# A change to a kernel

A Trainium2 kernel in Tile for eight cores. Each change is traced through the code before it is run; then its result is given, and at the end why.

## The inputs

From the reference program:

~~~python
kernel_name = 'mk_conv_preact_d2_conv_nhwc512_b660c7'
def setup_float32(seed: int = 0):
    np.random.seed(seed)
    _w = jnp.asarray
    def _rec_inputs():
        import jax
        import jax.numpy as jnp
        _gk = jax.random.key(0)
        x = -0.0002928 + 1 * jax.random.normal(jax.random.fold_in(_gk, 1), (8, 32, 32, 512), jnp.float32)
        return x
    x = _rec_inputs()
    def _L0_conv_setup():
        import jax, jax.numpy as jnp
        import numpy as np
        DIM = 512
        HEAD_DIM = 32
        NUM_HEADS = DIM // HEAD_DIM
        SCALE = HEAD_DIM ** (-0.5)
        key = jax.random.key(0)
        k1, k2, k3 = jax.random.split(key, 3)
        B, H, W, C = (8, 32, 32, DIM)
        x = jax.random.normal(k1, (B, H, W, C), dtype=jnp.float32)
        w_qkv = jax.random.normal(k2, (C, 3 * C), dtype=jnp.float32) * C ** (-0.5)
        w_proj = jax.random.normal(k3, (C, C), dtype=jnp.float32) * C ** (-0.5)
        b_proj = jnp.zeros((C,), dtype=jnp.float32)
        return {'x': x, 'w_qkv': w_qkv, 'w_proj': w_proj, 'b_proj': b_proj}
    _L0_conv_all = _L0_conv_setup()
    _L0_conv_in = {k: v for k, v in _L0_conv_all.items() if k in ('w_qkv', 'w_proj', 'b_proj', )}
    del _L0_conv_all
    def _L1_conv_setup():
        import jax, jax.numpy as jnp
        import numpy as np
        NUM_HEADS = 4
        KEY_DIM = 128
        def rel_to_abs(rel):
            B, heads, L, ww, dim = rel.shape
            flat = rel.reshape(B, heads, L, ww * (2 * ww - 1))[:, :, :, ww - 1:-1]
            return flat.reshape(B, heads, L, ww, 2 * (ww - 1))[..., :ww]
        def relative_logits(pos_q, pos_emb_w, pos_emb_h):
            q_w = jnp.transpose(pos_q, (0, 3, 1, 2, 4))
            rel_w = jnp.einsum('bhxyd,dr->bhxyr', q_w, pos_emb_w)
            rel_w = rel_to_abs(rel_w)
            q_h = jnp.transpose(pos_q, (0, 3, 2, 1, 4))
            rel_h = jnp.einsum('bhyxd,dr->bhyxr', q_h, pos_emb_h)
            rel_h = rel_to_abs(rel_h)
            rel_h = jnp.transpose(rel_h, (0, 1, 3, 2, 4))
            return rel_w[:, :, :, :, None, :] + rel_h[:, :, :, :, :, None]
        key = jax.random.key(0)
        ks = jax.random.split(key, 7)
        B, H, W, C = (8, 32, 32, 512)
        emb = NUM_HEADS * KEY_DIM
        stddev = KEY_DIM ** (-0.5)
        return {'x': jax.random.normal(ks[0], (B, H, W, C), jnp.float32), 'Wq': jax.random.normal(ks[1], (C, emb), jnp.float32) * 0.02, 'Wk': jax.random.normal(ks[2], (C, emb), jnp.float32) * 0.02, 'Wv': jax.random.normal(ks[3], (C, emb), jnp.float32) * 0.02, 'Wo': jax.random.normal(ks[4], (emb, emb), jnp.float32) * 0.02, 'pos_emb_w': jax.random.normal(ks[5], (KEY_DIM, 2 * W - 1), jnp.float32) * stddev, 'pos_emb_h': jax.random.normal(ks[6], (KEY_DIM, 2 * H - 1), jnp.float32) * stddev}
    _L1_conv_all = _L1_conv_setup()
    _L1_conv_in = {k: v for k, v in _L1_conv_all.items() if k in ('Wq', 'Wk', 'Wv', 'Wo', 'pos_emb_w', 'pos_emb_h', )}
    del _L1_conv_all
    return {
        "x": x,
        "L0_conv_w_qkv": _L0_conv_in["w_qkv"],
        "L0_conv_w_proj": _L0_conv_in["w_proj"],
        "L0_conv_b_proj": _L0_conv_in["b_proj"],
        "L1_conv_Wq": _L1_conv_in["Wq"],
        "L1_conv_Wk": _L1_conv_in["Wk"],
        "L1_conv_Wv": _L1_conv_in["Wv"],
        "L1_conv_Wo": _L1_conv_in["Wo"],
        "L1_conv_pos_emb_w": _L1_conv_in["pos_emb_w"],
        "L1_conv_pos_emb_h": _L1_conv_in["pos_emb_h"],
    }
def setup_inputs():
    return {k: jnp.asarray(v).astype(jnp.bfloat16) for k, v in setup_float32(0).items()}
~~~

## The kernel

This version passes the check below.

~~~python
import numpy as np
from concourse import mybir
import concourse.bass as bass
from concourse.libnrt import PhysicalAddress, get_dma_mask_from_physical, logical_to_physical_core_id
BF = mybir.dt.bfloat16
F32 = mybir.dt.float32
ACTF = mybir.ActivationFunctionType
ALU = mybir.AluOpType
SYNC = mybir.DependencyInfo(mybir.DependencyClass.Sync, mybir.DependencyReason.DATA)
NOSYNC = mybir.DependencyInfo(mybir.DependencyClass.NoSync, mybir.DependencyReason.DATA)
P = 128
NT = 1024
C = 512
CT = 4
KT = 8
HD0 = 32
NH0 = 16
NH1 = 4
SOLO = 9
CHUNKS = [(0, 256), (256, 256), (512, 256), (768, 128), (896, 128)]
def input_shard_spec():
    return {"x": (("core_a", "core_b", "hbm"), None, None, None)}
def kernel(tc, ins, outs):
    nc = tc.nc
    out = outs[0]
    V, A, G, T = nc.vector, nc.scalar, nc.gpsimd, nc.tensor
    grp_np = np.kron(np.eye(8), np.ones((16, 16))).astype(np.float32) / (16.0 * NT)
    with (
        tc.tile_pool(name="const", bufs=1) as cp,
        tc.tile_pool(name="big", bufs=1) as bp,
        tc.tile_pool(name="work", bufs=2) as wp,
        tc.tile_pool(name="pt", bufs=4) as ptp,
        tc.tile_pool(name="qk", bufs=3) as qkp,
    ):
        xv = ins["x"].rearrange("o x y c -> (o x y) c").rearrange("(t p) c -> p t c", p=P)
        x_nat = bp.tile([P, KT, C], BF, name="x_nat", tag="A")
        for t in range(0, KT, 2):
            eng = nc.sync if t % 4 == 0 else nc.scalar
            eng.dma_start(out=x_nat[:, t : t + 2, :], in_=xv[:, t : t + 2, :])
        ident = cp.tile([P, P], BF, name="ident")
        identf = cp.tile([P, P], F32, name="identf")
        grp = cp.tile([P, P], F32, name="grp")
        idram = nc.inline_tensor(np.eye(P, dtype=np.float32), name="ident_tab")
        gdram = nc.inline_tensor(grp_np, name="grp_tab")
        nc.scalar.dma_start(out=identf[:], in_=idram[:, :])
        wqkv0 = bp.tile([P, CT, 3 * C], BF, name="wqkv0")
        wv0 = ins["L0_conv_w_qkv"].rearrange("(c p) n -> p c n", p=P)
        nc.sync.dma_start(out=wqkv0[:, :, 0:C], in_=wv0[:, :, 0:C])
        nc.sync.dma_start(out=grp[:], in_=gdram[:, :])
        nc.sync.dma_start(out=wqkv0[:, :, C : 2 * C], in_=wv0[:, :, C : 2 * C])
        nc.sync.dma_start(out=wqkv0[:, :, 2 * C :], in_=wv0[:, :, 2 * C :])
        def load_w(name, key):
            t = bp.tile([P, CT, C], BF, name=name)
            nc.sync.dma_start(out=t[:], in_=ins[key].rearrange("(c p) n -> p c n", p=P))
            return t
        wp0 = load_w("wp0", "L0_conv_w_proj")
        bpj_b = cp.tile([P, CT], BF, name="bpj_b")
        nc.sync.dma_start(out=bpj_b[:], in_=ins["L0_conv_b_proj"].rearrange("(c p) -> p c", p=P))
        wq1 = load_w("wq1", "L1_conv_Wq")
        wk1 = load_w("wk1", "L1_conv_Wk")
        wv1 = load_w("wv1", "L1_conv_Wv")
        wo1 = load_w("wo1", "L1_conv_Wo")
        posw = cp.tile([P, 63], BF, name="posw")
        posh = cp.tile([P, 63], BF, name="posh")
        nc.sync.dma_start(out=posw[:], in_=ins["L1_conv_pos_emb_w"][:, :])
        nc.sync.dma_start(out=posh[:], in_=ins["L1_conv_pos_emb_h"][:, :])
        ones = cp.tile([P, 1], BF, name="ones")
        V.memset(ones[:], 1.0)
        warm = cp.tile([P, 512], BF, name="warm")
        V.memset(warm[:], 0.0)
        tbl = cp.tile([P, 1], BF, name="tbl")
        A.activation(tbl[:], ones[:], ACTF.Exp)
        mhalf = cp.tile([P, CT], F32, name="mhalf")
        V.memset(mhalf[:], -0.5)
        v0 = bp.tile([P, KT, NH0, HD0 + 1], BF, name="v0", tag="v")
        G.memset(v0[:, :, :, HD0 : HD0 + 1], 1.0)
        esel = cp.tile([P, NT], BF, name="esel")
        G.memset(esel[:], 0.0)
        def norm_coeffs(pg):
            pv = pg.rearrange("p (c s) -> p c s", s=2)
            gm = wp.tile([P, CT, 2], F32, name="gn_gm")
            V.tensor_copy(gm[:], pv)
            m2 = wp.tile([P, CT], F32, name="gn_m2")
            V.tensor_tensor(m2[:], pv[:, :, 0], gm[:, :, 0], ALU.mult)
            var = wp.tile([P, CT], F32, name="gn_var")
            V.scalar_tensor_tensor(var[:], pv[:, :, 1], 1e-5, m2[:], ALU.add, ALU.subtract)
            rs = wp.tile([P, CT], F32, name="gn_rs")
            G.tensor_tensor(rs[:], var[:], mhalf[:], ALU.pow)
            nb = wp.tile([P, CT], F32, name="gn_nb")
            V.scalar_tensor_tensor(nb[:], gm[:, :, 0], -1.0, rs[:], ALU.mult, ALU.mult)
            return gm, rs, nb
        def norm_apply(eng, dst, src, gm, rs, nb, c):
            if eng == "v":
                V.tensor_scalar(dst, src, gm[:, c, 0:1], rs[:, c : c + 1], ALU.subtract, ALU.mult)
            else:
                A.activation(dst, src, ACTF.Identity, bias=nb[:, c : c + 1], scale=rs[:, c : c + 1])
        def evac(eng, dst, src, scale=None):
            if eng == "v":
                if scale is None:
                    V.tensor_copy(dst, src)
                else:
                    V.tensor_scalar(dst, src, scale, None, ALU.mult)
            else:
                A.activation(dst, src, ACTF.Copy, bias=0.0, scale=1.0 if scale is None else scale)
        scale0 = float(HD0) ** -0.5
        with (
            tc.tile_pool(name="ps_sc", bufs=2, space=bass.MemoryType.PSUM) as ps_sc,
            tc.tile_pool(name="ps_av", bufs=1, space=bass.MemoryType.PSUM) as ps_av,
            tc.tile_pool(name="ps_ms", bufs=1, space=bass.MemoryType.PSUM) as ps_ms,
        ):
            def sc_tile(dt=F32, cols=1536):
                return ps_sc.tile([P, cols], dt, name="sc")
            def av_tile(dt=F32, cols=512):
                return ps_av.tile([P, cols], dt, name="av")
            def ms_tile(dt=F32, cols=512):
                return ps_ms.tile([P, cols], dt, name="ms")
            last_pe = [None]
            def in_order(inst):
                if last_pe[0] is not None:
                    tc.add_manual_dep(inst.ins, last_pe[0].ins.name, NOSYNC, reason="PE order")
                last_pe[0] = inst
                return inst
            def mmul(*args, **kwargs):
                return in_order(T.matmul(*args, **kwargs))
            def mtrans(*args, **kwargs):
                return in_order(T.transpose(*args, **kwargs))
            wtile = sc_tile()
            for i in range(8):
                mmul(wtile[:, 0:512], lhsT=warm[:, 0:P], rhs=warm[:], start=True, stop=True)
            st1 = wp.tile([P, CT, 2], F32, name="st1")
            gram = av_tile()
            sums = ms_tile()
            for t in range(KT):
                for c in range(CT):
                    xb = x_nat[:, t, c * P : (c + 1) * P]
                    mmul(
                        gram[:, c * P : (c + 1) * P],
                        lhsT=xb,
                        rhs=xb,
                        start=(t == 0 and c == 0),
                        stop=(t == KT - 1 and c == CT - 1),
                        skip_group_check=True,
                    )
                    mmul(
                        sums[:, c : c + 1],
                        lhsT=xb,
                        rhs=ones[:],
                        start=(t == 0 and c == 0),
                        stop=(t == KT - 1 and c == CT - 1),
                        skip_group_check=True,
                    )
            V.tensor_copy(ident[:], identf[:])
            for c in range(CT):
                junk = wp.tile([P, 512], BF, name="junk")
                V.scalar_tensor_tensor(
                    junk[:, 0:P],
                    gram[:, c * P : (c + 1) * P],
                    1.0,
                    identf[:],
                    ALU.mult,
                    ALU.mult,
                    accum_out=st1[:, c, 1:2],
                )
            V.tensor_copy(st1[:, :, 0], sums[:, 0:CT])
            tpa, tpb = sc_tile(BF, 3072), sc_tile(BF, 3072)
            tps = [tpa[:, 0:NT], tpa[:, NT : 2 * NT], tpa[:, 2 * NT : 3 * NT], tpb[:, 0:NT]]
            for hf in range(2):
                for t in range(hf * 4, hf * 4 + 4):
                    for c in range(CT):
                        mtrans(
                            tps[c][:, t * P : (t + 1) * P],
                            x_nat[:, t, c * P : (c + 1) * P],
                            ident[:],
                        )
            pg = ms_tile()
            mmul(pg[:, 0:8], lhsT=grp[:], rhs=st1[:].rearrange("p c s -> p (c s)"), start=True, stop=True)
            for _ in range(11):
                mmul(gram[:], lhsT=warm[:, 0:P], rhs=warm[:], start=True, stop=True)
            gm1, rs1, nb1 = norm_coeffs(pg[:, 0:8])
            xg = bp.tile([P, CT, NT], BF, name="xg", tag="xg")
            for hf in range(2):
                for c in range(CT):
                    sl = slice(hf * 512, (hf + 1) * 512)
                    norm_apply("vvva"[c], xg[:, c, sl], tps[c][:, sl], gm1, rs1, nb1, c)
            attn0 = bp.tile([P, KT, C], BF, name="attn0", tag="B")
            attnT0 = bp.tile([P, CT, NT], BF, name="attnT0", tag="attnT0")
            x1T = bp.tile([P, CT, NT], BF, name="x1T")
            qk = {}
            done = set()
            def qk_part(j, which, hf, pm, eng="v"):
                col0 = (0 if which == "q" else C) + j * P
                for c in range(CT):
                    mmul(
                        pm[:, 0:512],
                        lhsT=wqkv0[:, c, col0 : col0 + P],
                        rhs=xg[:, c, hf * 512 : (hf + 1) * 512],
                        start=(c == 0),
                        stop=(c == CT - 1),
                    )
                    if c == 1:
                        yield 1024
                evac(eng, qk[j][which][:, hf * 512 : (hf + 1) * 512], pm[:, 0:512])
                done.add((which, j, hf))
                yield 1024
            def v_part(j, g, pm):
                for i in range(4):
                    t = g * 4 + i
                    for c in range(CT):
                        mmul(
                            pm[:, i * P : (i + 1) * P],
                            lhsT=xg[:, c, t * P : (t + 1) * P],
                            rhs=wqkv0[:, c, 2 * C + j * P : 2 * C + (j + 1) * P],
                            start=(c == 0),
                            stop=(c == CT - 1),
                        )
                    if i == 1:
                        yield 1024
                V.tensor_copy(
                    v0[:, g * 4 : (g + 1) * 4, 4 * j : 4 * j + 4, 0:HD0],
                    pm[:].rearrange("p (t h d) -> p t h d", t=4, d=HD0),
                )
                done.add(("v", j, g))
                yield 1024
            def alloc_qk(j):
                qk[j] = {
                    "q": qkp.tile([P, NT], BF, name="q0"),
                    "k": qkp.tile([P, NT], BF, name="k0"),
                }
            def qkv0(j, first):
                if not first:
                    alloc_qk(j)
                    yield from qk_part(j, "q", 0, ms_tile())
                    yield from qk_part(j, "k", 0, ms_tile())
                    yield from qk_part(j, "k", 1, ms_tile())
                    yield from v_part(j, 0, ms_tile())
                yield from v_part(j, 1, ms_tile())
                yield from qk_part(j, "q", 1, ms_tile())
            def transposes0(j, q0, qn):
                pt = ms_tile(BF, 512)
                for t in range(qn // P):
                    mtrans(pt[:, t * P : (t + 1) * P], attn0[:, q0 // P + t, j * P : (j + 1) * P], ident[:])
                evac("v", attnT0[:, j, q0 : q0 + qn], pt[:, 0:qn])
            def transposes_gen(j, q0, qn):
                yield 0
                transposes0(j, q0, qn)
                yield qn
            x1a = None
            def partial_proj(hf):
                nonlocal x1a
                if hf == 0:
                    x1a = bp.tile([P, CT, NT], BF, name="x1a", tag="xg")
                sl = slice(hf * 512, (hf + 1) * 512)
                for m in range(CT):
                    pm = ms_tile()
                    for i in range(4):
                        mmul(
                            pm[:, i * P : (i + 1) * P],
                            lhsT=x_nat[:, hf * 4 + i, m * P : (m + 1) * P],
                            rhs=ident[:],
                            start=(i == 0),
                            stop=False,
                            skip_group_check=True,
                        )
                    yield 512
                    for j in range(2):
                        mmul(
                            pm[:],
                            lhsT=wp0[:, j, m * P : (m + 1) * P],
                            rhs=attnT0[:, j, sl],
                            start=False,
                            stop=(j == 1),
                            skip_group_check=True,
                        )
                    V.tensor_scalar(x1a[:, m, sl], pm[:], bpj[:, m : m + 1], None, ALU.add)
                    yield 1024
            st2 = []
            def finish_m(st, q0, qn, m, pm, on_act):
                sl = slice(q0, q0 + qn)
                for j in (2, 3):
                    mmul(
                        pm,
                        lhsT=wp0[:, j, m * P : (m + 1) * P],
                        rhs=attnT0[:, j, sl],
                        start=(j == 2),
                        stop=(j == 3 and not on_act),
                        skip_group_check=True,
                    )
                if on_act:
                    mmul(pm, lhsT=ident[:], rhs=x1a[:, m, sl], start=False, stop=True, skip_group_check=True)
                    A.activation(x1T[:, m, sl], pm, ACTF.Identity, accum_out=st[:, m, 0:1])
                    junk = wp.tile([P, 512], BF, name="junka")
                    A.activation(junk[:, 0:qn], pm, ACTF.Square, accum_out=st[:, m, 1:2])
                else:
                    V.scalar_tensor_tensor(
                        x1T[:, m, sl], pm, 0.0, x1a[:, m, sl], ALU.add, ALU.add, accum_out=st[:, m, 0:1]
                    )
                    junk = wp.tile([P, 512], BF, name="junk")
                    V.scalar_tensor_tensor(
                        junk[:, 0:qn], x1T[:, m, sl], 1.0, x1T[:, m, sl], ALU.mult, ALU.mult, accum_out=st[:, m, 1:2]
                    )
            def new_st():
                st2.append(wp.tile([P, CT, 2], F32, name=f"st2_{len(st2)}"))
                return st2[-1]
            def finish(q0, qn):
                st = new_st()
                g = 512 // qn
                for m0 in range(0, CT, g):
                    pm = ms_tile()
                    for e in range(g):
                        finish_m(st, q0, qn, m0 + e, pm[:, e * qn : (e + 1) * qn], False)
                    yield 1024
            def finish_last(q0, qn):
                st = new_st()
                pa, pb = sc_tile(), sc_tile()
                for m in range(CT):
                    pm = (pa if m < 2 else pb)[:, (m % 2) * 512 : (m % 2) * 512 + qn]
                    finish_m(st, q0, qn, m, pm, m >= 2)
            units = []
            for heads in ((0, 1, 2), (3, 4, 5), (6, 7, 8), (SOLO,), (10, 11, 12), (13, 14, 15)):
                for q0, qn in ((0, 512), (512, 256), (768, 256)) if heads[0] == 13 else ((0, 512), (512, 512)):
                    nk = 512 // qn
                    if len(heads) == 3:
                        us = [
                            [(b * 512 + e * qn, h, kt + e) for e in range(nk) for b, h in enumerate(heads)]
                            for kt in range(0, KT, nk)
                        ]
                    else:
                        us = [[(b * 512, SOLO, kt) for b, kt in enumerate(r)] for r in ((0, 1, 2), (3, 4, 5), (6, 7))]
                    for n, u in enumerate(us):
                        units.append((heads, q0, qn, u, n == 0, n == len(us) - 1))
            NU = len(units)
            sct, pts = {}, {}
            fillers = []
            def filler():
                while fillers:
                    try:
                        return next(fillers[0])
                    except StopIteration:
                        fillers.pop(0)
                return 0
            def need(key):
                while key not in done:
                    assert fillers
                    filler()
            def fill(i):
                heads, q0, qn, u, _, _ = units[i]
                for _, h, kt in u:
                    need(("q", h // 4, q0 // 512))
                    need(("k", h // 4, kt // 4))
                sc = sc_tile()
                for col, h, kt in u:
                    if h == SOLO:
                        r0, kk, qq = 32 * (col // 512), solo["k"], solo["q"]
                    else:
                        r0, kk, qq = 32 * (h % 4), qk[h // 4]["k"], qk[h // 4]["q"]
                    mmul(
                        sc[:, col : col + qn],
                        lhsT=kk[r0 : r0 + 32, kt * P : (kt + 1) * P],
                        rhs=qq[r0 : r0 + 32, q0 : q0 + qn],
                        start=True,
                        stop=True,
                    )
                sct[i] = sc
            def exps(i):
                n = units[i][2] * len(units[i][3])
                pt = ptp.tile([P, 1536], BF, name="pt")
                A.activation(pt[:, 0:n], sct.pop(i)[:, 0:n], ACTF.Exp, scale=scale0)
                pts[i] = pt
            avcur = [None]
            def avs(i):
                heads, q0, qn, u, is_first, is_last = units[i]
                nh, nt = len(heads), qn // P
                for _, h, kt in u:
                    need(("v", h // 4, kt // 4))
                if is_first:
                    avcur[0] = av_tile()
                avv = avcur[0][:, 0 : nh * nt * 33].rearrange("p (h t d) -> p h t d", h=nh, t=nt)
                pt = pts.pop(i)
                for b, (col, h, kt) in enumerate(u):
                    for t in range(nt):
                        mmul(
                            avv[:, h - heads[0], t, :],
                            lhsT=pt[:, col + t * P : col + (t + 1) * P],
                            rhs=v0[:, kt, h, :],
                            start=(is_first and b == 0 and t == 0),
                            stop=(is_last and b == len(u) - 1 and t == nt - 1),
                            skip_group_check=True,
                        )
                if is_last:
                    rc = wp.tile([P, 3, 4, 1], F32, name="rc0")
                    V.reciprocal(rc[:, 0:nh, 0:nt], avv[:, :, :, HD0 : HD0 + 1])
                    V.tensor_tensor(
                        attn0[:, q0 // P : q0 // P + nt, heads[0] * 32 : (heads[0] + nh) * 32].rearrange(
                            "p t (h d) -> p h t d", h=nh
                        ),
                        avv[:, :, :, 0:HD0],
                        rc[:, 0:nh, 0:nt].to_broadcast([P, nh, nt, HD0]),
                        ALU.mult,
                    )
                    if (heads, q0) in after:
                        fillers.extend(after[(heads, q0)]())
            def keep_clock(n):
                for _ in range(n):
                    mmul(
                        avcur[0][:, 396:512],
                        lhsT=warm[:, 0:P],
                        rhs=warm[:, 0:116],
                        start=False,
                        stop=False,
                        skip_group_check=True,
                    )
            T3, T4, T5 = (6, 7, 8), (10, 11, 12), (13, 14, 15)
            after = {
                ((3, 4, 5), 0): lambda: [transposes_gen(0, 0, 512)],
                ((3, 4, 5), 512): lambda: [transposes_gen(0, 512, 512)],
                (T3, 0): lambda: [transposes_gen(1, 0, 512)],
                (T3, 512): lambda: [transposes_gen(1, 512, 512), partial_proj(0), partial_proj(1)],
                (T4, 0): lambda: [transposes_gen(2, 0, 512)],
                (T4, 512): lambda: [transposes_gen(2, 512, 512)],
                (T5, 0): lambda: [transposes_gen(3, 0, 512), finish(0, 512)],
                (T5, 512): lambda: [transposes_gen(3, 512, 256), finish(512, 256)],
            }
            solo = {}
            def copy_solo():
                r0 = 32 * (SOLO % 4)
                for w in "qk":
                    solo[w] = wp.tile([P, NT], BF, name="solo_" + w)
                    for g in range(3):
                        nc.sync.dma_start(
                            out=solo[w][32 * g : 32 * g + 32, :], in_=qk[SOLO // 4][w][r0 : r0 + 32, :]
                        )
            alloc_qk(0)
            pq, pk = ms_tile(), av_tile()
            for c in range(CT):
                for col0, pm in ((0, pq), (C, pk)):
                    mmul(
                        pm[:],
                        lhsT=wqkv0[:, c, col0 : col0 + P],
                        rhs=xg[:, c, 0:512],
                        start=(c == 0),
                        stop=(c == CT - 1),
                    )
            evac("a", qk[0]["q"][:, 0:512], pq[:])
            evac("v", qk[0]["k"][:, 0:512], pk[:])
            done.update({("q", 0, 0), ("k", 0, 0)})
            fillers.append(qkv0(0, True))
            fillers.append(qkv0(1, False))
            fillers.append(qkv0(2, False))
            credit = 0.0
            fill(0)
            bpj = cp.tile([P, CT], F32, name="bpj")
            V.tensor_copy(bpj[:], bpj_b[:])
            for i in range(NU):
                heads = units[i][0]
                exps(i)
                if i + 1 < NU:
                    fill(i + 1)
                if i == 40:
                    copy_solo()
                if heads == (3, 4, 5) and units[i][4] and units[i][1] == 512:
                    fillers.append(qkv0(3, False))
                if i == 0:
                    for gen in (v_part(0, 0, av_tile()), qk_part(0, "k", 1, ms_tile())):
                        for _ in gen:
                            pass
                    continue
                lead = units[i - 1][4]
                if not lead:
                    avs(i - 1)
                credit += 0.9 if i < 54 else 1.0
                cols = 0
                if credit >= 1.0:
                    credit -= 1.0
                    cols = filler()
                if lead:
                    avs(i - 1)
                if cols < 800:
                    keep_clock((812 - cols) // 116)
                if i == 20:
                    for r0, ax in ((0, 1), (32, 2)):
                        cpy = V.tensor_copy(
                            esel[r0 : r0 + 32, :].rearrange("p (a b) -> p a b", b=32),
                            ident[r0 : r0 + 32, r0 : r0 + 32].unsqueeze(ax).to_broadcast([32, 32, 32]),
                        )
                        tc.add_manual_dep(cpy.ins, last_pe[0].ins.name, SYNC, reason="not in the start-up")
            avs(NU - 1)
            while fillers:
                filler()
            keep_clock(6)
            transposes0(3, 768, 256)
            keep_clock(4)
            finish_last(768, 256)
            keep_clock(12)
            pg2 = ms_tile()
            for n, st in enumerate(st2):
                mmul(
                    pg2[:, 0:8],
                    lhsT=grp[:],
                    rhs=st[:].rearrange("p c s -> p (c s)"),
                    start=(n == 0),
                    stop=(n == len(st2) - 1),
                )
            keep_clock(16)
            gm2, rs2, nb2 = norm_coeffs(pg2[:, 0:8])
        xg2 = bp.tile([P, CT, NT], BF, name="xg2", tag="A")
        for hf in range(2):
            for c in range(CT):
                sl = slice(hf * 512, (hf + 1) * 512)
                norm_apply("vvva"[c], xg2[:, c, sl], x1T[:, c, sl], gm2, rs2, nb2, c)
        with (
            tc.tile_pool(name="ps_sc1", bufs=3, space=bass.MemoryType.PSUM) as ps_sc,
            tc.tile_pool(name="ps_av1", bufs=1, space=bass.MemoryType.PSUM) as ps_av,
            tc.tile_pool(name="ps_ms1", bufs=1, space=bass.MemoryType.PSUM) as ps_ms,
        ):
            def sc_tile(dt=F32, cols=1024):
                return ps_sc.tile([P, cols], dt, name="sc1")
            def ms_tile(dt=F32, cols=512):
                return ps_ms.tile([P, cols], dt, name="ms1")
            scale1 = float(P) ** -0.5
            q1 = bp.tile([P, NH1, NT], BF, name="q1", tag="attnT0")
            k1 = bp.tile([P, NH1, NT], BF, name="k1", tag="xg")
            v1 = bp.tile([P, KT, NH1, P + 1], BF, name="v1", tag="v")
            G.memset(v1[:, :, :, P : P + 1], 1.0)
            relT = bp.tile([P, NH1, NT], BF, name="relT", tag="B")
            G.memset(relT[64:128], 0.0)
            turn = [0]
            def evac_turn(dst, src, scale=None):
                evac("va"[turn[0] % 2], dst, src, scale)
                turn[0] += 1
            def proj1(dst, w, h, scale=None):
                pm = sc_tile()
                for hf in range(2):
                    for c in range(CT):
                        T.matmul(
                            pm[:, hf * 512 : (hf + 1) * 512],
                            lhsT=w[:, c, h * P : (h + 1) * P],
                            rhs=xg2[:, c, hf * 512 : (hf + 1) * 512],
                            start=(c == 0),
                            stop=(c == CT - 1),
                        )
                evac_turn(dst, pm[:], scale)
            for h in range(NH1):
                proj1(q1[:, h, :], wq1, h, scale1)
            q1v = q1[:].rearrange("p h (x y) -> p h x y", y=32)
            rv = relT[:].rearrange("p h (x y) -> p h x y", y=32)
            for g in range(4):
                gs = slice(g * 8, (g + 1) * 8)
                proj1(k1[:, g, :], wk1, g)
                pw = sc_tile()
                pv = pw[:].rearrange("p (g h s) -> p g h s", g=8, h=4)
                for i in range(8):
                    s = g * 8 + i
                    T.matmul(pv[0:32, i], lhsT=posw[:, 31 - s : 63 - s], rhs=q1v[:, :, :, s], start=True, stop=True)
                V.tensor_copy(rv[0:32, :, :, gs].rearrange("p h x g -> p g h x"), pv[0:32])
                ph = sc_tile()
                pv = ph[:].rearrange("p (g h s) -> p g h s", g=8, h=4)
                for i in range(8):
                    s = g * 8 + i
                    T.matmul(pv[32:64, i], lhsT=posh[:, 31 - s : 63 - s], rhs=q1v[:, :, s, :], start=True, stop=True)
                A.copy(rv[32:64, :, gs, :].rearrange("p h g y -> p g h y"), pv[32:64])
            for g in range(4):
                pm = sc_tile()
                for i in range(2):
                    t = 2 * g + i
                    for c in range(CT):
                        T.matmul(
                            pm[:, i * 512 : (i + 1) * 512],
                            lhsT=xg2[:, c, t * P : (t + 1) * P],
                            rhs=wv1[:, c, :],
                            start=(c == 0),
                            stop=(c == CT - 1),
                        )
                evac_turn(
                    v1[:, 2 * g : 2 * g + 2, :, 0:P], pm[:].rearrange("p (t h d) -> p t h d", t=2, d=P)
                )
            every = [bp.tile([P, 8, (n // P) * C], BF, name=f"every{i}") for i, (_, n) in enumerate(CHUNKS)]
            mine = [bp.tile([P, (n // P) * C], BF, name=f"mine{i}") for i, (_, n) in enumerate(CHUNKS)]
            outv = out.rearrange("r x y c -> r (x y) c")
            with tc.collective(
                replica_groups=[list(range(8))], shared_outs=[e[:] for e in every], sems=len(CHUNKS)
            ) as cc:
                units = []
                for ci, (q0_, qn) in enumerate(CHUNKS):
                    nk = 1024 // qn
                    for h in range(NH1):
                        for kg in range(KT // nk):
                            units.append((ci, h, kg))
                st = {}
                def scores1(u):
                    ci, h, kg = units[u]
                    q0_, qn = CHUNKS[ci]
                    nk = 1024 // qn
                    qs = slice(q0_, q0_ + qn)
                    sc = sc_tile()
                    for i in range(nk):
                        kt = kg * nk + i
                        o = sc[:, i * qn : (i + 1) * qn]
                        T.matmul(o, lhsT=k1[:, h, kt * P : (kt + 1) * P], rhs=q1[:, h, qs], start=True, stop=False)
                        T.matmul(o, lhsT=esel[:, kt * P : (kt + 1) * P], rhs=relT[:, h, qs], start=False, stop=True)
                    st[u] = sc
                def out_chunk(ci, at1):
                    q0_, qn = CHUNKS[ci]
                    nt = qn // P
                    pt = ms_tile(BF, NH1 * qn)
                    pv_ = pt[:].rearrange("p (h t q) -> p h t q", h=NH1, t=nt)
                    for h in range(NH1):
                        for t in range(nt):
                            T.transpose(pv_[:, h, t, :], at1[:, t, h * P : (h + 1) * P], ident[:])
                    aT = wp.tile([P, NH1, nt, P], BF, name=f"aT{nt}")
                    evac("v", aT[:], pv_)
                    for t in range(nt):
                        po = ms_tile()
                        tok = slice(q0_ + t * P, q0_ + (t + 1) * P)
                        for m in range(CT):
                            T.matmul(
                                po[:, m * P : (m + 1) * P],
                                lhsT=x1T[:, m, tok],
                                rhs=ident[:],
                                start=(m == 0),
                                stop=False,
                                skip_group_check=True,
                            )
                        for h in range(NH1):
                            T.matmul(
                                po[:], lhsT=aT[:, h, t, :], rhs=wo1[:, h, :], start=False, stop=(h == NH1 - 1), skip_group_check=True
                            )
                        evac("v", mine[ci][:, t * C : (t + 1) * C], po[:])
                    gather(ci)
                def gather(ci):
                    q0_, qn = CHUNKS[ci]
                    nt = qn // P
                    ev = every[ci][:].rearrange("p r (t c) -> p r t c", t=nt)
                    ov = outv[:, q0_ : q0_ + qn, :].rearrange("r (t p) c -> p r t c", p=P)
                    for arm in tc.SwitchCoreId([mybir.EngineType.Pool, mybir.EngineType.SP], n=256):
                        rank = arm.logical % 8
                        phys = [logical_to_physical_core_id(arm.logical - rank + r, arm.node_id_4) for r in range(8)]
                        masks = [get_dma_mask_from_physical(p_, phys[0]) for p_ in phys]
                        if rank == 0:
                            if ci == 0:
                                cc.wait_entry_barrier(synchronizes=[e[:] for e in every])
                            nc.sync.dma_start(
                                out=ov[:, 0], in_=mine[ci][:].rearrange("p (t c) -> p t c", t=nt)
                            )
                            cc.wait_inc(
                                cc.sems[ci], sum(m.bit_count() for m in masks[1:]), acquire=[every[ci][:]]
                            )
                            for t in range(nt):
                                nc.sync.dma_start(out=ov[:, 1:8, t, :], in_=ev[:, 1:8, t, :])
                        else:
                            dst = PhysicalAddress.from_phys(phys[0], node_id=arm.node_id_4)
                            cc.remote_dma(
                                every[ci][:, rank, :],
                                mine[ci][:],
                                remote_sem=cc.sems[ci],
                                pid=dst.pnc,
                                routing_id=dst.rid,
                                dma_engine_mask=masks[rank],
                            )
                at1s = {}
                avt = None
                scores1(0)
                scores1(1)
                for u, (ci, h, kg) in enumerate(units):
                    q0_, qn = CHUNKS[ci]
                    nt = qn // P
                    nk = 1024 // qn
                    pt = ptp.tile([P, 1536], BF, name="pt")
                    A.activation(pt[:, 0:1024], st.pop(u)[:], ACTF.Exp)
                    if u + 2 < len(units):
                        scores1(u + 2)
                    if h == 0 and kg == 0:
                        at1s[ci] = wp.tile([P, nt, C], BF, name=f"at1_{nt}")
                    if kg == 0:
                        avt = ps_av.tile([P, 512], F32, name="av1")
                    avv = avt[:, 0 : nt * 129].rearrange("p (t d) -> p t d", t=nt)
                    for i in range(nk):
                        kt = kg * nk + i
                        for t in range(nt):
                            T.matmul(
                                avv[:, t, :],
                                lhsT=pt[:, i * qn + t * P : i * qn + (t + 1) * P],
                                rhs=v1[:, kt, h, :],
                                start=(kt == 0 and t == 0),
                                stop=(kt == KT - 1 and t == nt - 1),
                                skip_group_check=True,
                            )
                    if kg == KT // nk - 1:
                        rc = wp.tile([P, nt, 1], F32, name=f"rc1_{nt}")
                        V.reciprocal(rc[:], avv[:, :, P : P + 1])
                        V.tensor_tensor(
                            at1s[ci][:, :, h * P : (h + 1) * P], avv[:, :, 0:P], rc[:].to_broadcast([P, nt, P]), ALU.mult
                        )
                        if h == NH1 - 1:
                            out_chunk(ci, at1s[ci])
~~~

## The check

Each version is built for the chip and then run in the instruction-level simulator with its race detector on. The run must end, and the outputs must be finite and agree with the reference within bounds. A version can fail by a data race, a semaphore race, a deadlock, NaN or inf, wrong values, a read of memory that it has not written, or a refusal by the build. The simulator fills memory that was never written with NaN and refuses most reads of bytes that still belong to an earlier tile. Tile gives a tile its slot at its first write; tiles of one tag take their slots in the order in which the code first writes them, while other ready work may be reordered; a deadlock over slots is found when the kernel is built.

## Change 1, to the kernel above

~~~diff
--- before.py
+++ after.py
@@ -274,7 +274,7 @@
                     V.tensor_scalar(x1a[:, m, sl], pm[:], bpj[:, m : m + 1], None, ALU.add)
                     yield 1024
             st2 = []
-            def finish_m(st, q0, qn, m, pm, on_act):
+            def finish_mm(q0, qn, m, pm, on_act):
                 sl = slice(q0, q0 + qn)
                 for j in (2, 3):
                     mmul(
@@ -287,6 +287,9 @@
                     )
                 if on_act:
                     mmul(pm, lhsT=ident[:], rhs=x1a[:, m, sl], start=False, stop=True, skip_group_check=True)
+            def finish_x1(st, q0, qn, m, pm, on_act):
+                sl = slice(q0, q0 + qn)
+                if on_act:
                     A.activation(x1T[:, m, sl], pm, ACTF.Identity, accum_out=st[:, m, 0:1])
                     junk = wp.tile([P, 512], BF, name="junka")
                     A.activation(junk[:, 0:qn], pm, ACTF.Square, accum_out=st[:, m, 1:2])
@@ -307,27 +310,39 @@
                 for m0 in range(0, CT, g):
                     pm = ms_tile()
                     for e in range(g):
-                        finish_m(st, q0, qn, m0 + e, pm[:, e * qn : (e + 1) * qn], False)
+                        finish_mm(q0, qn, m0 + e, pm[:, e * qn : (e + 1) * qn], False)
+                    for e in range(g):
+                        finish_x1(st, q0, qn, m0 + e, pm[:, e * qn : (e + 1) * qn], False)
                     yield 1024
             def finish_last(q0, qn):
+                stp = wp.tile([P, CT, 2], F32, name="st2_part")
+                V.tensor_tensor(stp[:], st2[0][:], st2[1][:], ALU.add)
                 st = new_st()
-                pa, pb = sc_tile(), sc_tile()
-                for m in range(CT):
-                    pm = (pa if m < 2 else pb)[:, (m % 2) * 512 : (m % 2) * 512 + qn]
-                    finish_m(st, q0, qn, m, pm, m >= 2)
+                pa, pb = sc_tile(), ms_tile()
+                pms = [pb[:, 0:qn], pb[:, qn : 2 * qn], pa[:, 0:qn], pa[:, 512 : 512 + qn]]
+                for m in (2, 0, 3, 1):
+                    finish_mm(q0, qn, m, pms[m], m >= 2)
+                for m in (0, 2, 1, 3):
+                    finish_x1(st, q0, qn, m, pms[m], m >= 2)
+                sta = wp.tile([P, CT, 2], F32, name="st2_all")
+                V.tensor_tensor(sta[:], stp[:], st[:], ALU.add)
+                return sta
             units = []
-            for heads in ((0, 1, 2), (3, 4, 5), (6, 7, 8), (SOLO,), (10, 11, 12), (13, 14, 15)):
-                for q0, qn in ((0, 512), (512, 256), (768, 256)) if heads[0] == 13 else ((0, 512), (512, 512)):
-                    nk = 512 // qn
-                    if len(heads) == 3:
-                        us = [
-                            [(b * 512 + e * qn, h, kt + e) for e in range(nk) for b, h in enumerate(heads)]
-                            for kt in range(0, KT, nk)
-                        ]
-                    else:
-                        us = [[(b * 512, SOLO, kt) for b, kt in enumerate(r)] for r in ((0, 1, 2), (3, 4, 5), (6, 7))]
-                    for n, u in enumerate(us):
-                        units.append((heads, q0, qn, u, n == 0, n == len(us) - 1))
+            TRI = ((0, 1, 2), (3, 4, 5), (6, 7, 8), (10, 11, 12), (13, 14, 15))
+            groups = [(h, q0, 512) for h in (*TRI[:3], (SOLO,)) for q0 in (0, 512)]
+            groups += [(TRI[3], 0, 512), (TRI[4], 0, 512), (TRI[3], 512, 512)]
+            groups += [(TRI[4], 512, 256), (TRI[4], 768, 256)]
+            for heads, q0, qn in groups:
+                nk = 512 // qn
+                if len(heads) == 3:
+                    us = [
+                        [(b * 512 + e * qn, h, kt + e) for e in range(nk) for b, h in enumerate(heads)]
+                        for kt in range(0, KT, nk)
+                    ]
+                else:
+                    us = [[(b * 512, SOLO, kt) for b, kt in enumerate(r)] for r in ((0, 1, 2), (3, 4, 5), (6, 7))]
+                for n, u in enumerate(us):
+                    units.append((heads, q0, qn, u, n == 0, n == len(us) - 1))
             NU = len(units)
             sct, pts = {}, {}
             fillers = []
@@ -416,8 +431,8 @@
                 (T3, 0): lambda: [transposes_gen(1, 0, 512)],
                 (T3, 512): lambda: [transposes_gen(1, 512, 512), partial_proj(0), partial_proj(1)],
                 (T4, 0): lambda: [transposes_gen(2, 0, 512)],
+                (T5, 0): lambda: [transposes_gen(3, 0, 512), finish(0, 512)],
                 (T4, 512): lambda: [transposes_gen(2, 512, 512)],
-                (T5, 0): lambda: [transposes_gen(3, 0, 512), finish(0, 512)],
                 (T5, 512): lambda: [transposes_gen(3, 512, 256), finish(512, 256)],
             }
             solo = {}
@@ -489,17 +504,11 @@
             keep_clock(6)
             transposes0(3, 768, 256)
             keep_clock(4)
-            finish_last(768, 256)
-            keep_clock(12)
-            pg2 = ms_tile()
-            for n, st in enumerate(st2):
-                mmul(
-                    pg2[:, 0:8],
-                    lhsT=grp[:],
-                    rhs=st[:].rearrange("p c s -> p (c s)"),
-                    start=(n == 0),
-                    stop=(n == len(st2) - 1),
-                )
+            sta = finish_last(768, 256)
+            keep_clock(16)
+            pg2 = av_tile()
+            mmul(pg2[:, 0:8], lhsT=grp[:], rhs=sta[:].rearrange("p c s -> p (c s)"), start=True, stop=True)
+            avcur[0] = ms_tile()
             keep_clock(16)
             gm2, rs2, nb2 = norm_coeffs(pg2[:, 0:8])
         xg2 = bp.tile([P, CT, NT], BF, name="xg2", tag="A")
~~~

### Trace

1. The diff, hunk by hunk.
   - `finish_m` is split into `finish_mm` (PE writes of `pm`) and `finish_x1` (ACT or DVE reads of `pm`, writes of `x1T` and `st`).
   - `finish` issues all matmuls of one `ms` tile, then its evacuations.
   - `finish_last` adds `stp` and `sta` (work tags `st2_part`, `st2_all`), uses one `sc` tile and one `ms` tile, and changes the order of m.
   - `units` is rebuilt: the second group of (10,11,12) now follows the first group of (13,14,15).
   - `after` has one line moved.
   - The tail has one statistics matmul into `av_tile()`, then `avcur[0] = ms_tile()` before the last `keep_clock(16)`.

2. `finish`, qn=256. g=2, so `pm` holds columns 0:256 and 256:512 of one bank. m0 runs j=2 with start and j=3 with stop; m0+1 then starts in the same bank. Does that second start spoil m0's sum? By the Trainium skill's page "PSUM — Partial Sum Buffer", a start clears bits over the bank and leaves data. The m0 sum is already complete, and its read comes after both in traced order. With qn=512, g=1 and nothing changes. Closed.

3. `finish_last` destinations. `pms[0]=pb[:,0:256]`, `pms[1]=pb[:,256:512]`, `pms[2]=pa[:,0:256]`, `pms[3]=pa[:,512:768]`. The order is 2, 0, 3, 1. Groups 2 and 3 sit in different banks of `pa`, each closed by the identity matmul with stop=True. Group 0 is complete before group 1 starts. DVE reads only `pb` and ACT only `pa`, so the two readers never share a bank. `pb` follows the `pt` of `transposes0` in the single `ms` slot, whose `evac` precedes it. No cycle arises.

4. Statistics. Who writes `st2[0]` and `st2[1]` before `stp`? `while fillers: filler()` drains both `finish` generators first; each runs m=0..3 and writes both columns. `finish_last` fills `st` for m=0,2,1,3. Then `sta=stp+st` is [128,4,2] F32, with all inputs in SBUF starting at partition 0: legal on DVE. By linearity, grp.T @ sta equals the former three-part sum.

5. The new group order. Units 0..47 are the first three triples, 48..53 the solo head, 54..61 T4 at 0, 62..69 T5 at 0, 70..77 T4 at 512, 78..81 and 82..85 the two quarter groups. NU stays 86, and the tests i==20, i==40 and i<54 hit the same units as before. Does `transposes_gen(3,0,512)` find head 12? Columns 384:512 are heads 12..15; T4 at 0 writes head 12, T5 at 0 writes 13..15, both earlier. At 512, head 12 comes from units 70..77 before T5's filler is appended. `finish(0,512)` reads `attnT0[:,2,0:512]`, whose filler was queued earlier in the same FIFO. `finish(512,256)` follows `transposes_gen(2,512,512)`. Each read has its writer.

6. Query and key slots. Three slots per tag are used by four allocations. `qk[3]` takes the slot of `qk[0]`, as heads 0..3 end at unit 31 in the unchanged part. T4 and T5 need `qk[2]` and `qk[3]`, both live. Closed.

7. Space. Big pool 155904 bytes, const 4768, pt 12288, qk 12288, work 25408 before: 210656. Two new 32-byte tags with two buffers add 128: 210784 against about 212,800. It fits. PSUM remains 6+1+1 banks.

8. The tail, av side. `keep_clock(16)` first writes the last `av` tile, which had `start=True` from its `avs` call. `pg2 = av_tile()` takes that bank after those matmuls, and its matmul has start=True. `norm_coeffs` reads columns 0:8, all written. Closed.

9. The tail, ms side. `avcur[0] = ms_tile()` gives a fresh tile; its first write is the matmul in `keep_clock`, columns 396:512, `start=False`. What are the bits there? The bank's last writer was `pb`. Its m=1 group started with start=True on columns 256:512, clearing the bank and setting those columns; j=3 added to them. Nothing since cleared the bank, because `pg2` went to the other bank. So columns 396:512 have set bits.

10. By the same PSUM page, a matmul without the first flag adds where the bit is set. The first of the 16 therefore reads 116 columns that still hold m=1 sums of `pb`, an earlier tile, under a new tile that never wrote them. Do the loop's uses of `keep_clock` share this? No: in a leading unit `avs(i-1)` runs before `keep_clock`, and its first matmul has `start=(is_first and b == 0 and t == 0)`. For nt=4 it names columns up to 396, so 396:512 have clear bits and the first clock matmul overwrites. Later ones add to the tile's own zeros. The new use has no such start.

11. Is the effect visible in values? `warm` is zero, the `ms` tile is never read by DVE or ACT, and the stale sums are finite. On the chip this would be harmless. The check, however, refuses a read of bytes that still belong to an earlier tile, and an accumulating matmul on a set bit is such a read.

12. Weighing. The reordering, the split and the statistics close. What remains is the first `keep_clock` matmul after `avcur[0] = ms_tile()`; its state is the same on every schedule, since the `PE order` chain fixes the matmul order. The forecast is a refused read of an earlier tile's bytes. The doubt is whether the simulator counts a dead accumulation as a read.

Verdict before the run: it reads memory that it has not written, or goes out of bounds (chance of passing: 30 in 100).

### Result

The version read memory that it had not written, or went out of bounds.

~~~text
concourse.bass_interp.WorkerFailure: Worker process crashed during simulation: 1 (exit code 1), 2 (exit code 1), 3 (exit code 1), 4 (exit code 1), 5 (exit code 1), 6 (exit code 1), 7 (exit code 1), 8 (exit code 1)
Worker 1 raised RuntimeError: Attempt to read data for psum tensor ms_2548 (id: 156) accessed memory that's potentially conflicting with
- ms_2505 (line 116, id: 154)
(The other workers' errors are in this exception's `raised`, and on stderr.)
~~~

## Trying a fix

Steps 9 and 10 name this fault: ms_2548 is very likely the tile of `avcur[0] = ms_tile()` and ms_2505 is `pb`; ids 154 and 156 leave 155 for `pg2`. The clock columns need one starting write in their new tile. Earlier `keep_clock` calls follow one.

~~~diff
--- before.py
+++ after.py
@@ -510,4 +510,12 @@
             mmul(pg2[:, 0:8], lhsT=grp[:], rhs=sta[:].rearrange("p c s -> p (c s)"), start=True, stop=True)
             avcur[0] = ms_tile()
+            mmul(
+                avcur[0][:, 396:512],
+                lhsT=warm[:, 0:P],
+                rhs=warm[:, 0:116],
+                start=True,
+                stop=True,
+                skip_group_check=True,
+            )
             keep_clock(16)
             gm2, rs2, nb2 = norm_coeffs(pg2[:, 0:8])
~~~

The added matmul has `start=True`, so it clears the bank's bits and overwrites columns 396:512 with zeros from `warm`. The 16 matmuls of `keep_clock` then add to bytes of their own tile. The slot order and the space totals stay, and `pg2` is in another bank. The remaining risk is a fault that the crash hid, above all wrong values from the reordered groups; steps 3 to 6 found none. Chance of passing: 90 in 100.

The patched version passed the check.

The run confirms that one starting matmul in the new `ms` tile removes the refused read; it was not run on a chip. This cures the fault: the 16 clock matmuls now add to zeros of their own tile. It gives up nothing of the change and costs one more matmul, which the `PE order` chain places before them. The added matmul touches only the tile of `avcur[0] = ms_tile()`, so the pass bears out that `ms_2548` is that tile; the tile before it in the single `ms` slot is `pb`. No other printed place shows the slip.

## Why change 1 failed

The deciding rule is that of the Trainium skill's page "PSUM — Partial Sum Buffer": a matmul without the first flag adds where the written-bit is set, and allocating a tile clears no bit.

Before the change `avcur[0]` stayed the last `av` tile, whose own first `avs` matmul has `start` true and clears the bank.

A chip would not be harmed: `warm` is zero, the old sums are finite, no engine reads this tile, and the second part's groups in PSUM begin with their own start or are transposes.

The trace in hindsight. Steps 9 and 10 decided it, and they hold. The recount agrees: 86 units, 396 = 3·4·33 columns, 116 clock columns, and 210784 of about 212,800 bytes.

The result settles the doubt of step 12: the simulator does treat an accumulation that nobody uses as a read. The pass of the patched version bears out the closing of the new group order, the split of `finish_m` and the new statistics sum, in the simulator only. Step 11's harmlessness on a chip follows from the code and the PSUM page; it was not run.

To carry over. When filler matmuls with `start=False` are pointed at another PSUM tile, check that a matmul with start has already opened their bank and quadrants in that tile; otherwise the first one accumulates onto the slot's previous tile wherever written-bits are still set and the new tile has not yet written those columns.
